# A change to a kernel

A Trainium2 kernel in raw Bass. Each change is traced through the code before it is run; then its result is given, and at the end why.

## The inputs

From the reference program:

~~~python
kernel_name = 'mk_seq_postln_d1_jaxref_r4_d4c86f'
_drawn_inputs = setup_inputs
def setup_inputs(seed: int=0):
    np.random.seed(seed)
    _w = jnp.asarray
    def _L0_attn_setup():
        import jax, jax.numpy as jnp
        import numpy as np
        B, T, D = (2, 512, 1024)
        H = 32
        HKV = 1
        HD = D // H
        key = jax.random.key(seed)
        ks = jax.random.split(key, 9)
        s = lambda fan_in: 1.0 / np.sqrt(fan_in)
        return {'x': jax.random.normal(ks[0], (B, T, D), dtype=jnp.float32), 'wq_w': jax.random.normal(ks[1], (H * HD, D), dtype=jnp.float32) * s(D), 'wq_b': jax.random.normal(ks[2], (H * HD,), dtype=jnp.float32) * 0.02, 'wk_w': jax.random.normal(ks[3], (HKV * HD, D), dtype=jnp.float32) * s(D), 'wk_b': jax.random.normal(ks[4], (HKV * HD,), dtype=jnp.float32) * 0.02, 'wv_w': jax.random.normal(ks[5], (HKV * HD, D), dtype=jnp.float32) * s(D), 'wv_b': jax.random.normal(ks[6], (HKV * HD,), dtype=jnp.float32) * 0.02, 'wo_w': jax.random.normal(ks[7], (D, H * HD), dtype=jnp.float32) * s(H * HD), 'wo_b': jax.random.normal(ks[8], (D,), dtype=jnp.float32) * 0.02}
    _L0_attn_in = _L0_attn_setup()
    def _L0_ffn_setup():
        import jax, jax.numpy as jnp
        import numpy as np
        FP8_MAX = 448.0
        EPS = 1e-12
        key = jax.random.key(seed)
        kx, kw = jax.random.split(key)
        x = jax.random.normal(kx, (8, 512, 1024), dtype=jnp.float32)
        weight = jax.random.normal(kw, (1024, 1024), dtype=jnp.float32) * 0.02
        return {'x': x, 'weight': weight}
    _L0_ffn_in = _L0_ffn_setup()
    _d = {'L0_attn_x': _L0_attn_in['x'], 'L0_attn_wq_w': _L0_attn_in['wq_w'], 'L0_attn_wq_b': _L0_attn_in['wq_b'], 'L0_attn_wk_w': _L0_attn_in['wk_w'], 'L0_attn_wk_b': _L0_attn_in['wk_b'], 'L0_attn_wv_w': _L0_attn_in['wv_w'], 'L0_attn_wv_b': _L0_attn_in['wv_b'], 'L0_attn_wo_w': _L0_attn_in['wo_w'], 'L0_attn_wo_b': _L0_attn_in['wo_b'], 'L0_ffn_weight': _L0_ffn_in['weight']}
    _x0 = _d['L0_attn_x']
    _d['L0_attn_x'] = jax.random.normal(jax.random.fold_in(jax.random.key(seed), 1), (2, 2048, 1024), dtype=_x0.dtype)
    del _x0
    return _d
def setup_inputs(seed=0):
    import zlib
    import numpy as np
    out = dict(_drawn_inputs(seed))
    spreads = {}
    factors = {'L0_attn_wq_b': 31.818, 'L0_attn_wk_b': 64.0, 'L0_attn_wo_b': 3.015}
    for name, (base, spread) in spreads.items():
        noise = np.random.default_rng([zlib.crc32(name.encode()), seed]).standard_normal(out[name].shape)
        drawn = base * np.exp(spread * noise) if base else spread * noise
        out[name] = jnp.asarray(drawn.astype(out[name].dtype))
    for name, factor in factors.items():
        out[name] = (out[name] * factor).astype(out[name].dtype)
    return out
~~~

## The kernel

This version passes the check below. Parts that the changes do not touch are left out, as marked.

~~~python
from contextlib import ExitStack
import concourse.bass as bass
from concourse import mybir
F32 = mybir.dt.float32
F32R = mybir.dt.float32r
BF16 = mybir.dt.bfloat16
I32 = mybir.dt.int32
ALU = mybir.AluOpType
ACT = mybir.ActivationFunctionType
AX = mybir.AxisListType
RMAX = bass.bass_isa.ReduceOp.max
P = 128
FP8_MAX = 448.0
SCALE_EPS = 1e-12
LN_EPS = 1e-5
EXP_SAFE = 60.0
MASKED = -3.0e38
def build(nc, x_t, x, w_qkv, b_qkv, w_o, b_o, w_f, out, B, T, H):
    D = x.shape[1]
    HD = D // H
    KT = D // P
    NB = 512
    TB = B * T // NB
    JB = T // NB
    QT = NB // P
    TT = T // P
    TILES = B * TT
    HG = P // HD
    G = H // HG
    MT = G + 1
    NH = D // 512
    SR = 3 * HD
    SM = SR + 2
    SCALE = float(HD) ** -0.5
    SAFE_NORMS = (EXP_SAFE / SCALE) ** 2
    SLOTS = QT
    TILES_KEPT = 4
    REPS = HD // HG
    FIXED = 4 + HG
    LN = 8
    LN2 = 6
    assert HG == 4 and NH == 2 and TB == KT and G == 2 * QT and JB % 2 == 0 and TT % 2 == 0 and TILES % 4 == 0
    q_hi_d = nc.dram_tensor("q_hi_d", (TB, H * HD, NB), F32).ap()
    q_lo_d = nc.dram_tensor("q_lo_d", (TB, H * HD, NB), F32).ap()
    max_d = nc.dram_tensor("max_d", (2, TB, H, NB), F32).ap()
    wf_sim_d = nc.dram_tensor("wf_sim_d", (P, KT, D), F32).ap()
    x1_d = nc.dram_tensor("x1_d", (TILES, P, D), F32).ap()
    x_tiles = x.rearrange("(n p) d -> n p d", p=P)
    out_tiles = out.rearrange("(n p) d -> n p d", p=P)
    ctx = ExitStack()
    def sem(name):
        return ctx.enter_context(nc.semaphore(name))
    with ctx:
        def sb(name, shape, dt=F32, stack=ctx):
            return stack.enter_context(nc.sbuf_tensor(name, shape, dt))
        ident = sb("ident", [P, P])
        amax_x = sb("amax_x", [P, TILES])
# ... lines 58 to 65 left out
        moments = sb("moments", [P, 2, 4])
# ... lines 67 to 76 left out
            bias = sb("bias", [P, MT], F32, s)
# ... lines 78 to 92 left out
        with ExitStack() as s:
# ... lines 94 to 100 left out
            s.enter_context(nc.sbuf_tensor("wo_stage_rest", [P, 2 * D - 2 * P], F32))
# ... lines 102 to 114 left out
            res = sb("res", [P, 2, D], F32, s)
            q_st = [t[:].rearrange("p h (c n) -> p (h c) n", n=P) for t in (q_st0, q_st1, q_st2)]
        with ExitStack() as s:
            wf_hi = sb("wf_hi", [P, KT, D], F32R, s)
            s.enter_context(nc.sbuf_tensor("bo_place", [P, D], F32))
            wf_lo = sb("wf_lo", [P, KT, D], F32R, s)
            s.enter_context(nc.sbuf_tensor("res_place", [P, D], F32))
# ... lines 122 to 129 left out
        bank = ctx.enter_context(nc.psum_tensor("bank", [P, 8, 512], F32))
        Y_BANK, DEN_BANK, KV_BANK = 7, 6, 6
# ... lines 132 to 179 left out
        pv_done = sem("pv_done")
        acc_done = sem("acc_done")
        den_done = sem("den_done")
        den_read = sem("den_read")
        spread_done = sem("spread_done")
        pv_moved = sem("pv_moved")
        att_ready = sem("att_ready")
        att_hi_cut = sem("att_hi_cut")
        att_cut = sem("att_cut")
        y_done = sem("y_done")
        y_read = sem("y_read")
        res_in = [sem("res_in0"), sem("res_in1")]
        ln1 = sem("ln1")
        x1_sent = [sem("x1_sent0"), sem("x1_sent1")]
        piece_in = sem("piece_in")
        piece_clip = sem("piece_clip")
        piece_sent = sem("piece_sent")
        wf_in = [sem(f"wf_in{k}") for k in range(KT)]
        scale_steps = sem("scale_steps")
        wf_hi_cut, wf_cut = sem("wf_hi_cut"), sem("wf_cut")
        g_all = sem("g_all")
        x1_in = [sem(f"x1_in{i}") for i in range(4)]
        sim_ready = sem("sim_ready")
        t_done = sem("t_done")
        t_hi = sem("t_hi")
        t_lo = sem("t_lo")
# ... lines 206 to 209 left out
        PAIR = 2 * (TT + 1)
        pairs = [(b, k) for b in range(B) for k in range(TT // 2)]
        tiles = [(b, i) for b, k in pairs for i in (TT - 1 - k, k)]
        groups = []
        for p in range(len(pairs)):
            a, c = 2 * p, 2 * p + 1
            if p < len(pairs) - 1:
                groups += [(a, 0), (c, 0), (a, 1), (c, 1)]
            else:
                groups += [(a, 0), (a, 1), (c, 0), (c, 1)]
        lengths = [tiles[q][1] + 1 for q, u in groups]
        begins = [sum(lengths[:n]) for n in range(len(groups))]
        steps = [(n, t) for n in range(len(groups)) for t in range(lengths[n])]
        STEPS = len(steps)
        SLOTS_OVER = 14
        den_at = []
        for n in range(len(groups)):
            at = begins[n] + lengths[n] + 1
            den_at.append(max(at, den_at[-1] + 4) if n else at)
        group_of_den = {at: n for n, at in enumerate(den_at)}
        group_of_end = {begins[n] + lengths[n] - 1: n for n in range(len(groups))}
        last_group = {q: n for n, (q, u) in enumerate(groups)}
        def places(q):
            p, second = divmod(q, 2)
            if p < len(pairs) - 2:
                names = (21, 24, 29, 30, 32, 37, 38, 40, 42) if second else (4, 7, 12, 13, 15, 20, 21, 23, 25)
                base = (p + 1) * PAIR
            elif p == len(pairs) - 2:
                names = (17, 20, 23, 24, 26, 29, 30, 32, 33) if second else (4, 7, 10, 11, 13, 16, 17, 19, 20)
                base = (p + 1) * PAIR
            else:
                names = (39, 40, 40, 41, 40, 40, 41, 42, 43) if second else (30, 33, 34, 35, 36, 37, 38, 39, 40)
                base = p * PAIR
            return [base + at for at in names]
        def at_place(name):
            return {places(q)[name]: q for q in range(TILES)}
        SPLIT, HALF0, HALF0_END, SUM0, HALF1, HALF1_END, SUM1, SCALE_ROW, LARGEST = range(9)
        split_at, sum0_at, sum1_at = at_place(SPLIT), at_place(SUM0), at_place(SUM1)
        scale_at, largest_at = at_place(SCALE_ROW), at_place(LARGEST)
        fillers = {}
        for q in range(TILES):
            at = places(q)
            for half, first, last in ((0, at[HALF0], at[HALF0_END]), (1, at[HALF1], at[HALF1_END])):
                for place in range(first, last + 1):
                    fillers.setdefault(place, []).append((q, half, place - first, last - first + 1))
        PIECE_EVERY, PIECE_CLIP = 6, 4
        def tile_row(q):
            return tiles[q][0] * TT + tiles[q][1]
        def key_tile(s):
            n, t = steps[s]
            b, i = tiles[groups[n][0]]
            return b * TT + (i if t == 0 else t - 1)
        def attended(n):
            q, u = groups[n]
            return flat(att[:, q % TILES_KEPT, u * HG:(u + 1) * HG])
        def y_bank(q, half):
            return DEN_BANK if q == TILES - 1 and half == 1 else Y_BANK
        def wait_apart(eng, semaphore, value):
            eng.wait_ge(semaphore, value)
            eng.sem_inc(passed, 1)
        def one(ap):
            return ap.rearrange("p a n -> p (a n)")
        def flat(ap):
            return ap.rearrange("p k n -> p (k n)")
        block = ctx.enter_context(nc.Block())
        @block.sync
        def _(sp):
            sp.dma_start(bias[:], b_qkv).then_inc(b_in, 16)
            def load_w(m):
                if m >= 2:
                    sp.wait_ge(w_cut, m - 1)
                sp.dma_start(w_stage[:, m % 2], w_qkv[:, m]).then_inc(w_in[m % 2], 16)
# ... lines 282 to 304 left out
            def part_of(n):
                q, u = groups[n]
                b, i = tiles[q]
                return b * JB + i // QT, slice(u * H // 2, (u + 1) * H // 2), slice(i % QT * P, (i % QT + 1) * P)
            def load_queries(n):
                tb, heads, cols = part_of(n)
                for rows, src in ((0, q_hi_h), (HD, q_lo_h), (2 * HD, q_hi_h)):
                    sp.dma_start(q_st[n % 3][rows:rows + HD].bitcast(F32), src[tb, :, heads, cols]).then_inc(q_in[n % 3], 16)
            def load_maxima(n):
                tb, heads, cols = part_of(n)
                sp.dma_start(q_st[n % 3][SR:SM].bitcast(F32), max_d[:, tb, heads, cols]).then_inc(q_in[n % 3], 16)
# ... lines 316 to 356 left out
            for s in range(STEPS + SLOTS_OVER):
# ... lines 358 to 364 left out
                if k < KT:
                    if place == 0:
                        if k >= 1:
                            sp.wait_ge(piece_sent, 16 * k)
                        sp.dma_start(piece[:], w_f[:, k]).then_inc(piece_in, 16)
                    if place == PIECE_CLIP + 1:
                        sp.wait_ge(piece_clip, 2 * k + 2)
                        sp.dma_start(wf_sim_d[:, k], piece[:]).then_inc(piece_sent, 16)
                if s in split_at:
                    q = split_at[s]
                    if q >= 2:
                        sp.wait_ge(x1_sent[q % 2], 16 * (q // 2))
                        sp.wait_ge(ln1, (q - 1) * LN)
                    sp.dma_start(res[:, q % 2], x_tiles[tile_row(q)]).then_inc(res_in[q % 2], 16)
                if s - 1 in scale_at:
                    q = scale_at[s - 1]
                    sp.wait_ge(ln1, q * LN + LN - 1)
                    sp.dma_start(x1_d[tile_row(q)], res[:, q % 2]).then_inc(x1_sent[q % 2], 16)
            sp.wait_ge(spread_done, len(groups))
            sp.wait_ge(piece_sent, 16 * KT)
            for k in range(KT):
                sp.dma_start(wf[:, k], wf_sim_d[:, k]).then_inc(wf_in[k], 16)
            sp.wait_ge(x1_sent[1], 16 * 4)
            for r in range(4):
                sp.dma_start(x1[:, r], x1_d[r]).then_inc(x1_in[r], 16)
            for i in range(2):
                sp.wait_ge(x1_sent[i], 16 * (TILES // 2))
            with sp.Fori(1, TILES // 4) as i:
                for r in range(4):
                    sp.wait_ge(f_read, i * 4 + r + 1)
                    sp.dma_start(x1[:, r], x1_d[bass.ds(i * 4 + r, 1)].rearrange("a p d -> p (a d)")).then_inc(x1_in[r], 16)
            for i in range(2):
                sp.wait_ge(y_sent[i], 16 * (TILES // 2 + 1))
        @block.gpsimd
        def _(pool):
# ... lines 400 to 420 left out
            nc.gpsimd.affine_select(out=spread[:].rearrange("p c (h d) -> p (c h) d", d=HD), in_=spread[:].rearrange("p c (h d) -> p (c h) d", d=HD),
                                    compare_op=ALU.not_equal, fill=1.0, base=0, pattern=[[-REPS, QT * HG], [0, HD]], channel_multiplier=1).then_inc(fixed, 1)
            def inverse_deviation(moments, done, before):
                wait_apart(pool, done, before + (NH + 1))
                nc.gpsimd.tensor_scalar(moments[:, 1:2], moments[:, 1:2], LN_EPS, None, ALU.add).then_inc(done, 1)
                wait_apart(pool, done, before + (NH + 2))
                nc.gpsimd.tensor_tensor(moments[:, 2:3], moments[:, 1:2], exponent[:], ALU.pow).then_inc(done, 1)
            def shift_of(moments, done, before):
                wait_apart(pool, done, before + (NH + 3))
                nc.gpsimd.tensor_scalar(moments[:, 3:4], moments[:, 0:1], moments[:, 2:3], -1.0, ALU.mult, ALU.mult).then_inc(done, 1)
            def cut_x(i, r):
                tb = i * 2 + r
                wait_apart(pool, qkv_done, tb * MT + MT)
                if r == 1:
                    pool.wait_ge(w_cut, MT)
                for half in range(2):
                    k = slice(half * KT // 2, (half + 1) * KT // 2)
                    u = tb * 2 + half
                    wait_apart(pool, xt_in, u * 16 + 16)
                    nc.gpsimd.tensor_copy(xt_hi[:, r, k], xt_raw[:, k]).then_inc(xt_hi_cut, 1)
                    pool.wait_ge(xt_hi_cut, u + 1)
                    nc.gpsimd.tensor_tensor(xt_lo[r][:, k], xt_raw[:, k], xt_hi[:, r, k].bitcast(F32), ALU.subtract).then_inc(xt_cut, 1)
# ... lines 443 to 457 left out
            nc.gpsimd.memset(share[:].bitcast(F32), 2.0 / P).then_inc(fixed, 1)
            for s in range(STEPS + SLOTS_OVER):
                if s < STEPS and steps[s][1] == 0:
                    for p in range(2):
                        pool.wait_ge(p_done, 2 * s + p + 3)
                        tri = prob[:, s % SLOTS, 2 * p:2 * p + 2].rearrange("p g (a n) -> p (g a) n", n=P)
                        nc.gpsimd.affine_select(out=tri, in_=tri, compare_op=ALU.is_ge, fill=0.0, base=0,
                                                pattern=[[0, 2 * HG], [1, P]], channel_multiplier=-1).then_inc(masked, 1)
                if s in split_at:
                    q = split_at[s]
                    pool.wait_ge(att_hi_cut, q + 1)
                    nc.gpsimd.tensor_tensor(att_lo[:], att[:, q % TILES_KEPT], att_hi[:].bitcast(F32), ALU.subtract).then_inc(att_cut, 1)
                if s in sum1_at:
                    q = sum1_at[s]
                    inverse_deviation(moments[:, q % 2], ln1, q * LN)
                    shift_of(moments[:, q % 2], ln1, q * LN)
            pool.wait_ge(scale_steps, 1)
            nc.gpsimd.partition_all_reduce(small[:, 9:10], small[:, 8:9], P, RMAX).then_inc(g_all, 1)
            pool.wait_ge(scale_steps, 4)
            pool.wait_ge(sim_ready, 2)
            def clip(i, r):
                n = i * 4 + r
                pool.wait_ge(x1_in[r % 4], i * 16 + 16 * (r // 4 + 1))
                wait_apart(pool, t_done, n + 1)
                nc.gpsimd.tensor_scalar(x_sim[:, r % 2], x1[:, r % 4], small[:, 14:15], FP8_MAX, ALU.mult, ALU.min).then_inc(sim_ready, 1)
                wait_apart(pool, sim_ready, n * 2 + 1)
                nc.gpsimd.tensor_scalar(x_sim[:, r % 2], x_sim[:, r % 2], -FP8_MAX, None, ALU.max).then_inc(sim_ready, 1)
            clip(0, 1)
            with pool.Fori(0, TILES // 4 - 1) as i:
# ... lines 487 to 495 left out
        def _(act):
# ... lines 497 to 513 left out
            def send(tb, m):
                act.wait_ge(lo_cut, tb * G + (m + 3))
                rows = slice(m * P, (m + 1) * P)
                act.dma_start(q_hi_d[bass.ds(tb, 1), rows].rearrange("a p n -> p (a n)"), part_hi[:, m % 2].bitcast(F32)).then_inc(part_sent[m % 2], 16)
                act.dma_start(q_lo_d[bass.ds(tb, 1), rows].rearrange("a p n -> p (a n)"), part_lo[:, m % 2].bitcast(F32)).then_inc(part_sent[m % 2], 16)
            def add_bias(tb, m, at):
                act.wait_ge(qkv_done, tb * MT + (at + 1 + 2 * MT))
                if m == G:
                    nc.scalar.activation(one(kv[:, bass.ds(tb, 1)]), bank[:, KV_BANK], ACT.Identity, bias=bias[:, m:m + 1]).then_inc(raw_ready, 1)
                else:
                    u = tb * G + m
                    act.wait_ge(lo_cut, u + 1)
                    nc.scalar.activation(raw[:, m % 2], bank[:, m % 2], ACT.Identity, bias=bias[:, m:m + 1]).then_inc(raw_ready, 1)
                    act.wait_ge(norm_done, u + 1)
                    nc.scalar.activation(sq[:, m % 2], bank[:, m % 2], ACT.Square, bias=bias[:, m:m + 1]).then_inc(sq_ready, 1)
            with act.Fori(0, TB - 1) as tb:
                for m in range(MT):
# ... lines 531 to 533 left out
            def square_keys(tb):
                act.wait_ge(centred, tb // JB + 1)
                if tb >= 2:
                    act.wait_ge(k_norm_done, tb - 1)
                nc.scalar.activation(k_square[0:HD, tb % 2], kv[0:HD, tb], ACT.Square).then_inc(k_sq, 1)
            def upper_wo(k):
                act.wait_ge(wo_in[k % 4], 16 * (k // 4 + 1))
                nc.scalar.activation(wo_hi[:, k], wo_stage[:, k % 4], ACT.Copy).then_inc(wo_hi_cut, 1)
# ... lines 542 to 554 left out
            with act.If(needed == 1):
                act.sem_inc(m_sent, 32 * JB)
                with act.Fori(0, B) as b:
                    with act.Fori(0, H) as h:
                        act.wait_ge(m_lo_cut, b * H + h + 2)
                        for c, part in ((0, max_hi), (1, max_lo)):
                            for j in range(JB):
                                act.dma_start(max_d[c].rearrange("t h (q p) -> (t h) q p", p=P)[bass.ds(b * (JB * H) + j * H + h, 1)].rearrange("a q p -> (a q) p"),
                                              part[j * QT:(j + 1) * QT].bitcast(F32)).then_inc(m_sent, 16)
            act.wait_ge(bo_in, 16)
            nc.scalar.activation(bo_parts[:], piece[:], ACT.Copy).then_inc(bo_cut, 1)
            for s in range(STEPS + SLOTS_OVER):
                if s < STEPS:
                    act.wait_ge(pv_done, s + 1)
                    act.wait_ge(acc_done, s + 1)
                    for p in range(2):
                        act.wait_ge(s_done, 2 * s + p + 2)
                        nc.scalar.activation(prob[:, s % SLOTS, 2 * p:2 * p + 2], bank[:, 2 * p:2 * p + 2], ACT.Exp, scale=SCALE).then_inc(p_done, 1)
                if s - 2 in group_of_end:
                    n = group_of_end[s - 2]
                    q = groups[n][0]
                    if n == 0:
                        for sent in part_sent:
                            act.wait_ge(sent, 32 * (TB * G // 2 + 1))
                    act.wait_ge(pv_done, s - 1 + SLOTS)
                    if q >= TILES_KEPT:
                        act.wait_ge(att_cut, q - TILES_KEPT + 1)
                    nc.scalar.activation(attended(n), bank[:, 4 + n % 2], ACT.Copy).then_inc(pv_moved, 1)
                if s in split_at:
                    q = split_at[s]
                    act.wait_ge(att_ready, last_group[q] + 3)
                    act.wait_ge(y_done, 2 * q)
                    nc.scalar.activation(att_hi[:], att[:, q % TILES_KEPT], ACT.Copy).then_inc(att_hi_cut, 1)
                if s in scale_at:
                    q = scale_at[s]
                    act.wait_ge(ln1, q * LN + LN - 2)
                    nc.scalar.activation(res[:, q % 2], res[:, q % 2], ACT.Identity, bias=moments[:, q % 2, 3:4], scale=moments[:, q % 2, 2:3]).then_inc(ln1, 1)
            act.wait_ge(y_done, 2 * TILES)
            for k in range(KT):
                act.wait_ge(wf_in[k], 16)
                nc.scalar.activation(wf_hi[:, k], wf[:, k], ACT.Copy).then_inc(wf_hi_cut, 1)
            def upper(r, n):
                act.wait_ge(t_done, n + 3)
                act.wait_ge(f_done, n + 1)
                nc.scalar.activation(xs_hi[:, r % 2].rearrange("p k n -> p (k n)"),
                                     bank[:, 2 * (r % 2):2 * (r % 2) + 2].rearrange("p k n -> p (k n)"), ACT.Copy).then_inc(t_hi, 1)
            def store(r, n):
                act.wait_ge(ln2, n * LN2 + 6)
                act.dma_start(out_tiles[bass.ds(n, 1)].rearrange("a p d -> p (a d)"), y2[:, r % 2]).then_inc(y_sent[r % 2], 16)
# ... lines 604 to 614 left out
        def _(dve):
            def moments_of(z, stats, moments, done, before):
                for h in range(NH):
                    nc.vector.bn_stats(stats[:, h], z[:, h * 512:(h + 1) * 512]).then_inc(done, 1)
                wait_apart(dve, done, before + NH)
                nc.vector.bn_aggr(moments[:, 0:2], stats[:]).then_inc(done, 1)
            def normalise(z, moments, done, before):
                dve.wait_ge(done, before + (NH + 3))
                nc.vector.tensor_scalar(z, z, moments[:, 0:1], moments[:, 2:3], ALU.subtract, ALU.mult).then_inc(done, 1)
            dve.sem_inc(wf_tile_read, 1)
            dve.sem_inc(norm_read, 2)
# ... lines 626 to 630 left out
            def lower_x(half):
                k = slice(half * KT // 2, (half + 1) * KT // 2)
                dve.wait_ge(xt_hi_cut, half + 1)
                nc.vector.tensor_tensor(xt_lo[0][:, k], xt_raw[:, k], xt_hi[:, 0, k].bitcast(F32), ALU.subtract).then_inc(xt_cut, 1)
# ... lines 635 to 642 left out
            def norm(tb, m):
                dve.wait_ge(norm_done, tb * G + (m + 3))
                nc.vector.reduce_max(norms[:, bass.ds(tb, 1), m:m + 1].rearrange("p a b -> p (a b)"), bank[:, 2 + m % 2], AX.X).then_inc(norm_read, 1)
            def cut_queries(tb, m, at):
                u = tb * G + m
                dve.wait_ge(raw_ready, tb * MT + (at + 3))
                dve.wait_ge(part_sent[m % 2], tb * (16 * G) + 32 * (m // 2 + 1))
                nc.vector.tensor_copy(part_hi[:, m % 2], raw[:, m % 2]).then_inc(hi_cut, 1)
                dve.wait_ge(hi_cut, u + 1)
                nc.vector.tensor_tensor(part_lo[:, m % 2], raw[:, m % 2], part_hi[:, m % 2].bitcast(F32), ALU.subtract).then_inc(lo_cut, 1)
                if m >= 1:
                    norm(tb, m - 1)
                if m == 1:
                    dve.wait_ge(wf_tile_in, tb * 16 + 16)
                    nc.vector.tensor_reduce(amax_w[:, bass.ds(tb, 1)], wf_tile[:], AX.X, ALU.max, apply_absolute_value=True).then_inc(wf_tile_read, 1)
            def sum_keys(tb, at):
                dve.wait_ge(raw_ready, tb * MT + (at + 3))
                nc.vector.reduce_sum(centre_part[0:SR, bass.ds(tb, 1)], one(kv[0:SR, bass.ds(tb, 1)]), AX.X).then_inc(k_summed, 1)
            with dve.Fori(0, TB - 1) as tb:
                for m in range(G):
# ... lines 663 to 665 left out
            def centre_keys(b):
                keys = kv[0:SR, b * JB:(b + 1) * JB]
                dve.wait_ge(k_summed, TB + 2 * b)
                nc.vector.reduce_sum(centre[0:SR, b:b + 1], centre_part[0:SR, b * JB:(b + 1) * JB], AX.X).then_inc(k_summed, 1)
                dve.wait_ge(k_summed, TB + 2 * b + 1)
                nc.vector.tensor_scalar(centre[0:SR, b:b + 1], centre[0:SR, b:b + 1], 1.0 / T, None, ALU.mult).then_inc(k_summed, 1)
                dve.wait_ge(k_summed, TB + 2 * b + 2)
                nc.vector.tensor_scalar(keys, keys, centre[0:SR, b:b + 1], None, ALU.subtract).then_inc(centred, 1)
            def lower_keys(pair):
                blocks = slice(2 * pair, 2 * pair + 2)
                dve.wait_ge(k_hi_cut, pair + 1)
                nc.vector.tensor_tensor(keys[2 * HD:SR, blocks], kv[2 * HD:SR, blocks], keys[2 * HD:SR, blocks].bitcast(F32), ALU.subtract).then_inc(k_lo_cut, 1)
            def key_norm(tb):
                dve.wait_ge(k_norm_done, tb + 1)
                nc.vector.reduce_max(norms[:, tb, G:MT], bank[:, 6 + tb % 2], AX.X).then_inc(k_norm_read, 1)
            def lower_wo(k):
                dve.wait_ge(wo_hi_cut, k + 1)
                nc.vector.tensor_tensor(wo_lo[:, k], wo_stage[:, k % 4], wo_hi[:, k].bitcast(F32), ALU.subtract).then_inc(wo_cut, 1)
# ... lines 684 to 703 left out
            dve.wait_ge(bound_steps, 1)
            nc.vector.tensor_reduce(small[:, 0:1], norms[:, :, 0:G], AX.XY, ALU.max).then_inc(bound_steps, 1)
            nc.vector.tensor_reduce(small[0:HD, 1:2], one(norms[0:HD, :, G:MT]), AX.X, ALU.max).then_inc(bound_steps, 1)
            nc.vector.tensor_reduce(small[:, 2:3], amax_w[:], AX.X, ALU.max).then_inc(bound_steps, 1)
            dve.wait_ge(bound_all, 1)
            nc.vector.tensor_tensor(small[:, 6:7], small[:, 3:4], small[:, 4:5], ALU.mult).then_inc(bound_steps, 1)
            dve.wait_ge(bound_steps, 5)
            nc.vector.tensor_scalar(flag[:], small[:, 6:7], SAFE_NORMS, None, ALU.is_gt).then_inc(flag_ready, 1)
            nc.vector.tensor_scalar(small[:, 13:14], small[:, 5:6], SCALE_EPS, None, ALU.max).then_inc(bound_steps, 1)
            dve.wait_ge(bound_steps, 6)
            nc.vector.reciprocal(small[:, 17:18], small[:, 13:14]).then_inc(bound_steps, 1)
# ... lines 715 to 720 left out
            with dve.If(needed == 1):
# ... lines 722 to 724 left out
                with dve.Fori(0, B) as b:
                    with dve.Fori(0, H) as h:
                        n = b * H + h
                        for q in range(TT):
                            scores = bank[:, 4 * (q % 2):4 * (q % 2) + 4].rearrange("p a n -> p (a n)")[:, 0:(q + 1) * P]
                            dve.wait_ge(m_s_done, n * TT + (q + 1))
                            nc.vector.reduce_max(row_max[:, q:q + 1], scores, AX.X).then_inc(m_s_read, 1)
                        dve.wait_ge(m_turned, n + 3)
                        dve.wait_ge(m_sent, n * (32 * JB) + 32 * JB)
                        nc.vector.tensor_copy(max_hi[:], bank[0:TT, 0, 0:P]).then_inc(m_hi_cut, 1)
                        dve.wait_ge(m_hi_cut, n + 1)
                        nc.vector.tensor_tensor(max_lo[:], bank[0:TT, 0, 0:P], max_hi[:].bitcast(F32), ALU.subtract).then_inc(m_lo_cut, 1)
            def invert(n):
                dve.wait_ge(den_done, n + 3)
                nc.vector.reciprocal(r_den[:], bank[:, DEN_BANK, 0:P]).then_inc(den_read, 1)
            def normalise_group(n):
                dve.wait_ge(spread_done, n + 1)
                dve.wait_ge(pv_moved, n + 3)
                nc.vector.tensor_tensor(attended(n), attended(n), bank[:, DEN_BANK], ALU.mult).then_inc(att_ready, 1)
            def add_residual(q, half):
                cols = slice(half * 512, (half + 1) * 512)
                dve.wait_ge(y_done, 2 * q + half + 1)
                dve.wait_ge(res_in[q % 2], 16 * (q // 2 + 1))
                nc.vector.tensor_tensor(res[:, q % 2, cols], bank[:, y_bank(q, half)], res[:, q % 2, cols], ALU.add).then_inc(y_read, 1)
            dve.wait_ge(bo_cut, 1)
            nc.vector.tensor_tensor(bo_parts[P // 2:P], piece[P // 2:P], bo_parts[P // 2:P].bitcast(F32), ALU.subtract).then_inc(bo_cut, 1)
            for s in range(STEPS + SLOTS_OVER):
                if s < STEPS:
# ... lines 753 to 755 left out
                        dve.wait_ge(den_done, n + 1)
                    if t == 0 and lengths[n] == 1:
                        dve.wait_ge(masked, 2 * n + 2)
                        nc.vector.tensor_copy(acc[:, n % 2], new).then_inc(acc_done, 1)
                    elif t == 1:
                        dve.wait_ge(masked, 2 * n + 2)
                        dve.wait_ge(p_done, 2 * s + 4)
                        nc.vector.tensor_tensor(acc[:, n % 2], prob[:, (s - 1) % SLOTS], new, ALU.add).then_inc(acc_done, 2)
                    elif t > 1:
                        dve.wait_ge(p_done, 2 * s + 4)
                        dve.wait_ge(acc_done, s + SLOTS)
                        nc.vector.tensor_tensor(acc[:, n % 2], acc[:, n % 2], new, ALU.add).then_inc(acc_done, 1)
                if s - 1 in group_of_den:
                    invert(group_of_den[s - 1])
                if s - 3 in group_of_den:
                    normalise_group(group_of_den[s - 3])
                k, place = divmod(s, PIECE_EVERY)
                if k < KT and place == PIECE_CLIP:
                    dve.wait_ge(piece_in, 16 * (k + 1))
                    nc.vector.tensor_scalar(piece[:], piece[:], small[:, 15:16], FP8_MAX, ALU.mult, ALU.min).then_inc(piece_clip, 1)
                    dve.wait_ge(piece_clip, 2 * k + 1)
                    nc.vector.tensor_scalar(piece[:], piece[:], -FP8_MAX, None, ALU.max).then_inc(piece_clip, 1)
                if s in sum0_at:
                    add_residual(sum0_at[s], 0)
                if s in sum1_at:
                    q = sum1_at[s]
                    add_residual(q, 1)
                    dve.wait_ge(y_read, 2 * q + 2)
                    moments_of(res[:, q % 2], stats[:, q % 2], moments[:, q % 2], ln1, q * LN)
                if s in largest_at:
                    q = largest_at[s]
                    dve.wait_ge(ln1, q * LN + LN - 1)
                    nc.vector.tensor_reduce(amax_x[:, q:q + 1], res[:, q % 2], AX.X, ALU.max, apply_absolute_value=True).then_inc(ln1, 1)
            dve.wait_ge(ln1, LN * TILES)
            nc.vector.tensor_reduce(small[:, 8:9], amax_x[:], AX.X, ALU.max).then_inc(scale_steps, 1)
            dve.wait_ge(g_all, 1)
            nc.vector.tensor_scalar(small[:, 12:13], small[:, 9:10], SCALE_EPS, None, ALU.max).then_inc(scale_steps, 1)
            dve.wait_ge(scale_steps, 2)
            nc.vector.reciprocal(small[:, 16:17], small[:, 12:13]).then_inc(scale_steps, 1)
            dve.wait_ge(scale_steps, 3)
            nc.vector.tensor_scalar(small[:, 14:15], small[:, 16:17], FP8_MAX, None, ALU.mult).then_inc(scale_steps, 1)
            dve.wait_ge(scale_steps, 4)
            dve.wait_ge(x1_in[0], 16)
            nc.vector.tensor_scalar(x_sim[:, 0], x1[:, 0], small[:, 14:15], FP8_MAX, ALU.mult, ALU.min).then_inc(sim_ready, 1)
            dve.wait_ge(sim_ready, 1)
            nc.vector.tensor_scalar(x_sim[:, 0], x_sim[:, 0], -FP8_MAX, None, ALU.max).then_inc(sim_ready, 1)
            nc.vector.tensor_tensor(small[:, 18:19], small[:, 14:15], small[:, 15:16], ALU.mult).then_inc(scale_steps, 1)
            dve.wait_ge(scale_steps, 5)
            nc.vector.reciprocal(small[:, 19:20], small[:, 18:19]).then_inc(scale_steps, 1)
            def lower_wf(k):
                dve.wait_ge(wf_hi_cut, k + 1)
                nc.vector.tensor_tensor(wf_lo[:, k], wf[:, k], wf_hi[:, k].bitcast(F32), ALU.subtract).then_inc(wf_cut, 1)
            def lower(r, n):
                dve.wait_ge(t_hi, n + 1)
                dve.wait_ge(f_done, n + 1)
                nc.vector.tensor_tensor(xs_lo[:, r % 2].rearrange("p k n -> p (k n)"),
                                        bank[:, 2 * (r % 2):2 * (r % 2) + 2].rearrange("p k n -> p (k n)"),
                                        xs_hi[:, r % 2].rearrange("p k n -> p (k n)").bitcast(F32), ALU.subtract).then_inc(t_lo, 1)
            def finish(i, r, n):
                s = r % 2
                z = y2[:, s]
                dve.wait_ge(f_done, n + 3)
                dve.wait_ge(y_sent[s], i * 32 + 16 * (r // 2 + 1))
                nc.vector.scalar_tensor_tensor(out=z, in0=bank[:, 4 + 2 * s:4 + 2 * s + NH].rearrange("p a n -> p (a n)"), scalar=small[:, 19:20],
                                               in1=x1[:, r], op0=ALU.mult, op1=ALU.add).then_inc(f_read, 1)
                dve.wait_ge(f_read, n + 5)
                moments_of(z, stats2[:, s], moments2[:, s], ln2, n * LN2)
                normalise(z, moments2[:, s], ln2, n * LN2)
# ... lines 824 to 838 left out
        def _(pe):
            THREE = ((0, 0), (1, 0), (0, 1))
# ... lines 841 to 848 left out
            def norm(tb, m):
                pe.wait_ge(sq_ready, tb * G + (m + 3))
                pe.wait_ge(norm_read, tb * G + (m + 1))
                nc.tensor.matmul(bank[:, 2 + m % 2], head_sum[:], sq[:, m % 2], start=True, stop=True).then_inc(norm_done, 1)
            def project(tb, r, m):
                pe.wait_ge(w_cut, m + 1)
# ... lines 855 to 859 left out
                for k in range(KT):
                    if k % (KT // 2) == 0:
                        pe.wait_ge(xt_cut, tb * 2 + (2 + k // (KT // 2) + 1))
                    for a, c in THREE:
                        last = nc.tensor.matmul(dst, (w_hi, w_lo)[a][:, m, k], (xt_hi[:, r], xt_lo[r])[c][:, k],
                                                start=(k == 0 and a == c == 0), stop=(k == KT - 1 and c == 1))
                last.then_inc(qkv_done, 1)
            def project_block(tb, r):
                for m in range(MT):
                    project(tb, r, m)
                    if m >= 1:
                        norm(tb, m - 1)
# ... lines 872 to 875 left out
            def turn_values():
                pe.wait_ge(raw_ready, (TB - 1) * MT + 3)
                for tt in range(TILES):
                    tb, q = tt // QT, tt % QT
                    last = nc.tensor.transpose(bank[:, 4 + tt // (TILES // 2), tt % (TILES // 2) * HD:(tt % (TILES // 2) + 1) * HD],
                                               kv[SR:P, tb, q * P:(q + 1) * P], ident[SR:P, SR:P])
                last.then_inc(v_turned, 1)
            def key_norm(tb):
                pe.wait_ge(k_sq, tb + 1)
                if tb >= 2:
                    pe.wait_ge(k_norm_read, tb - 1)
                nc.tensor.matmul(bank[:, 6 + tb % 2], head_sum[0:HD, :], k_square[0:HD, tb % 2], start=True, stop=True).then_inc(k_norm_done, 1)
# ... lines 888 to 900 left out
            with pe.If(needed == 1):
                pe.sem_inc(m_turned, 2)
                with pe.Fori(0, B) as b:
                    with pe.Fori(0, H // 2) as hp:
                        for r in range(2):
                            n = b * H + r + hp * 2
                            pe.wait_ge(m_q_in[r], b * (48 * H // 2) + hp * 48 + 48)
                            for q in range(TT):
# ... lines 909 to 912 left out
                                for c in range(q // 4 + 1):
# ... lines 914 to 917 left out
                                    if own:
                                        last = nc.tensor.matmul(dst[:, width - P:width], ident_bf[:], mask_bf[:], start=False, stop=True)
                                last.then_inc(m_s_done, 1)
                            pe.wait_ge(m_s_read, n * TT + (TT + 2))
                            nc.tensor.transpose(bank[0:TT, 0, 0:P], row_max[:], ident[:]).then_inc(m_turned, 1)
            pe.wait_ge(fixed, FIXED + 1)
            pe.wait_ge(k_lo_cut, TB // 2)
            pe.wait_ge(v_copied, 1)
            def half_projection(q, half, part, parts):
                todo = [(k, a, c) for k in range(KT) for a, c in THREE]
                cols = slice(half * 512, (half + 1) * 512)
                dst = bank[:, y_bank(q, half)]
                if part == 0:
                    pe.wait_ge(wo_cut, KT)
                    pe.wait_ge(bo_cut, 2)
                    pe.wait_ge(att_cut, q + 1)
                    if y_bank(q, half) == Y_BANK:
                        pe.wait_ge(y_read, 2 * q + half)
                    else:
                        pe.wait_ge(att_ready, len(groups) + 2)
                    nc.tensor.matmul(dst, share[:], bo_parts[:, cols], start=True, stop=False, skip_group_check=True)
                for at in range(len(todo) * part // parts, len(todo) * (part + 1) // parts):
                    k, a, c = todo[at]
                    last = nc.tensor.matmul(dst, (att_hi, att_lo)[a][:, k], (wo_hi, wo_lo)[c][:, k, cols],
                                            start=False, stop=(at == len(todo) - 1), skip_group_check=True)
                if part == parts - 1:
                    last.then_inc(y_done, 1)
            def scores(s):
                n, t = steps[s]
                if t == 0:
                    pe.wait_ge(q_in[n % 3], 64 * (n // 3 + 1))
                queries = q_st[n % 3].rearrange("p (a g) n -> p a g n", g=HG)
                k = key_tile(s)
                for p in range(2):
                    pe.wait_ge(p_done, 2 * s + p + 1)
                    for g in (2 * p, 2 * p + 1):
                        last = nc.tensor.matmul(bank[:, g].rearrange("p (a n) -> p a n", n=P), keys[:, k // QT, k % QT * P:(k % QT + 1) * P], queries[:, :, g], start=True, stop=True)
                    last.then_inc(s_done, 1)
            def weigh_values(s):
                n, t = steps[s]
                if t == 0:
                    pe.wait_ge(pv_moved, n + 1)
                    pe.wait_ge(masked, 2 * n + 2)
                pe.wait_ge(p_done, 2 * s + 4)
                k = key_tile(s)
                for g in range(HG):
                    last = nc.tensor.matmul(bank[g * HD:(g + 1) * HD, 4 + n % 2], v_t[:, k // QT, k % QT], prob[:, s % SLOTS, g],
                                            start=(t == 0), stop=(t == lengths[n] - 1), skip_group_check=True)
                last.then_inc(pv_done, 1)
            def denominators(n):
                pe.wait_ge(att_ready, n + 2)
                pe.wait_ge(acc_done, begins[n] + lengths[n] + SLOTS)
                for g in range(HG):
                    for c in range(QT):
                        last = nc.tensor.matmul(bank[c * HD:(c + 1) * HD, DEN_BANK, 0:P], head_col[:, g], acc[:, n % 2, g, c * P:(c + 1) * P],
                                                start=(g == 0), stop=(g == HG - 1), skip_group_check=True)
                last.then_inc(den_done, 1)
            def spread_out(n):
                pe.wait_ge(den_read, n + 1)
                for c in range(QT):
                    last = nc.tensor.matmul(bank[:, DEN_BANK, c * P:(c + 1) * P], spread[:, c], r_den[:], start=True, stop=True)
                last.then_inc(spread_done, 1)
            for s in range(-1, STEPS + SLOTS_OVER):
                if s + 1 < STEPS:
                    scores(s + 1)
                if 1 <= s <= STEPS:
                    weigh_values(s - 1)
                if s in group_of_den:
                    denominators(group_of_den[s])
                if s - 3 in group_of_den:
                    spread_out(group_of_den[s - 3])
                for q, half, part, parts in fillers.get(s, []):
                    half_projection(q, half, part, parts)
            def turn(r, n):
                pe.wait_ge(sim_ready, n * 2 + 2)
                pe.wait_ge(t_lo, n + 1)
                for k in range(KT):
                    last = nc.tensor.transpose(bank[:, 2 * (r % 2) + k // 4, (k % 4) * P:(k % 4 + 1) * P], x_sim[:, r % 2, k * P:(k + 1) * P], ident[:])
                last.then_inc(t_done, 1)
            def product(r, n):
                pe.wait_ge(t_lo, n + 3)
                pe.wait_ge(f_read, n + 3)
                for h in range(NH):
                    cols = slice(h * 512, (h + 1) * 512)
                    for k in range(KT):
                        pe.wait_ge(wf_cut, k + 1)
                        for a, c in THREE:
                            last = nc.tensor.matmul(bank[:, 4 + 2 * (r % 2) + h], (xs_hi, xs_lo)[a][:, r % 2, k], (wf_hi, wf_lo)[c][:, k, cols],
                                                    start=(k == 0 and a == c == 0), stop=(k == KT - 1 and c == 1))
                last.then_inc(f_done, 1)
            pe.wait_ge(y_read, 2 * TILES)
            turn(0, 0)
            with pe.Fori(0, TILES // 4 - 1) as i:
# ... lines 1011 to 1019 left out
HEADS = 32
def kernel(L0_attn_x, L0_attn_wq_w, L0_attn_wq_b, L0_attn_wk_w, L0_attn_wk_b, L0_attn_wv_w, L0_attn_wv_b,
# ... lines 1022 to 1026 left out
    B, T, D = x.shape
    kt = D // P
    def by_partition(w):
        return np.ascontiguousarray(w.reshape(kt, P, -1).transpose(1, 0, 2))
# ... lines 1031 to 1044 left out
    aps = {n: nc.dram_tensor(n, a.shape, mybir.dt.from_np(a.dtype), kind="ExternalInput").ap() for n, a in arrays.items()}
    out = nc.dram_tensor("out", (B * T, D), F32, kind="ExternalOutput").ap()
# ... lines 1047 to 1050 left out
~~~

## The check

Each version is built for the chip and then run in the instruction-level simulator with its race detector on. The run must end, and the outputs must be finite and agree with the reference within bounds. A version can fail by a data race, a semaphore race, a deadlock, NaN or inf, wrong values, a read of memory that it has not written, or a refusal by the build. The simulator fills memory that was never written with NaN and refuses most reads of bytes that still belong to an earlier tile.

## Change 1, to the kernel above

~~~diff
--- before.py
+++ after.py
@@ -221,37 +221,41 @@
         begins = [sum(lengths[:n]) for n in range(len(groups))]
         steps = [(n, t) for n in range(len(groups)) for t in range(lengths[n])]
         STEPS = len(steps)
-        SLOTS_OVER = 14
+        BATCHES = STEPS // 2
+        BATCHES_OVER = 5
+        SLOTS_OVER = 2 * BATCHES_OVER
         den_at = []
         for n in range(len(groups)):
-            at = begins[n] + lengths[n] + 1
-            den_at.append(max(at, den_at[-1] + 4) if n else at)
+            at = (begins[n] + lengths[n] + 2) // 2
+            den_at.append(max(at, den_at[-1] + 2) if n else at)
         group_of_den = {at: n for n, at in enumerate(den_at)}
-        group_of_end = {begins[n] + lengths[n] - 1: n for n in range(len(groups))}
+        moved_at = {}
+        for n in range(len(groups)):
+            moved_at.setdefault((begins[n] + lengths[n] - 1) // 2 * 2 + 3, []).append(n)
         last_group = {q: n for n, (q, u) in enumerate(groups)}
         def places(q):
             p, second = divmod(q, 2)
             if p < len(pairs) - 2:
-                names = (21, 24, 29, 30, 32, 37, 38, 40, 42) if second else (4, 7, 12, 13, 15, 20, 21, 23, 25)
+                names = (21, 24, 30, 30, 32, 38, 38, 39, 44, 45) if second else (4, 6, 12, 12, 14, 20, 20, 22, 27, 28)
                 base = (p + 1) * PAIR
             elif p == len(pairs) - 2:
-                names = (17, 20, 23, 24, 26, 29, 30, 32, 33) if second else (4, 7, 10, 11, 13, 16, 17, 19, 20)
+                names = (17, 20, 24, 24, 26, 30, 30, 32, 36, 37) if second else (4, 6, 10, 10, 12, 16, 16, 18, 22, 23)
                 base = (p + 1) * PAIR
             else:
-                names = (39, 40, 40, 41, 40, 40, 41, 42, 43) if second else (30, 33, 34, 35, 36, 37, 38, 39, 40)
+                names = (39, 40, 40, 40, 40, 40, 40, 40, 41, 42) if second else (31, 34, 34, 34, 36, 36, 36, 37, 40, 41)
                 base = p * PAIR
             return [base + at for at in names]
         def at_place(name):
             return {places(q)[name]: q for q in range(TILES)}
-        SPLIT, HALF0, HALF0_END, SUM0, HALF1, HALF1_END, SUM1, SCALE_ROW, LARGEST = range(9)
-        split_at, sum0_at, sum1_at = at_place(SPLIT), at_place(SUM0), at_place(SUM1)
+        SPLIT, HALF0, HALF0_END, SUM0, HALF1, HALF1_END, SUM1, DEVIATION, SCALE_ROW, LARGEST = range(10)
+        split_at, sum0_at, sum1_at, deviation_at = at_place(SPLIT), at_place(SUM0), at_place(SUM1), at_place(DEVIATION)
         scale_at, largest_at = at_place(SCALE_ROW), at_place(LARGEST)
         fillers = {}
         for q in range(TILES):
             at = places(q)
             for half, first, last in ((0, at[HALF0], at[HALF0_END]), (1, at[HALF1], at[HALF1_END])):
-                for place in range(first, last + 1):
-                    fillers.setdefault(place, []).append((q, half, place - first, last - first + 1))
+                for place in range(first // 2, last // 2 + 1):
+                    fillers.setdefault(place, []).append((q, half, place - first // 2, (last - first) // 2 + 1))
         PIECE_EVERY, PIECE_CLIP = 6, 4
         def tile_row(q):
             return tiles[q][0] * TT + tiles[q][1]
@@ -467,8 +471,8 @@
                     q = split_at[s]
                     pool.wait_ge(att_hi_cut, q + 1)
                     nc.gpsimd.tensor_tensor(att_lo[:], att[:, q % TILES_KEPT], att_hi[:].bitcast(F32), ALU.subtract).then_inc(att_cut, 1)
-                if s in sum1_at:
-                    q = sum1_at[s]
+                if s in deviation_at:
+                    q = deviation_at[s]
                     inverse_deviation(moments[:, q % 2], ln1, q * LN)
                     shift_of(moments[:, q % 2], ln1, q * LN)
             pool.wait_ge(scale_steps, 1)
@@ -570,13 +574,12 @@
                     for p in range(2):
                         act.wait_ge(s_done, 2 * s + p + 2)
                         nc.scalar.activation(prob[:, s % SLOTS, 2 * p:2 * p + 2], bank[:, 2 * p:2 * p + 2], ACT.Exp, scale=SCALE).then_inc(p_done, 1)
-                if s - 2 in group_of_end:
-                    n = group_of_end[s - 2]
+                for n in moved_at.get(s, []):
                     q = groups[n][0]
                     if n == 0:
                         for sent in part_sent:
                             act.wait_ge(sent, 32 * (TB * G // 2 + 1))
-                    act.wait_ge(pv_done, s - 1 + SLOTS)
+                    act.wait_ge(pv_done, begins[n] + lengths[n] + SLOTS)
                     if q >= TILES_KEPT:
                         act.wait_ge(att_cut, q - TILES_KEPT + 1)
                     nc.scalar.activation(attended(n), bank[:, 4 + n % 2], ACT.Copy).then_inc(pv_moved, 1)
@@ -765,10 +768,10 @@
                         dve.wait_ge(p_done, 2 * s + 4)
                         dve.wait_ge(acc_done, s + SLOTS)
                         nc.vector.tensor_tensor(acc[:, n % 2], acc[:, n % 2], new, ALU.add).then_inc(acc_done, 1)
-                if s - 1 in group_of_den:
-                    invert(group_of_den[s - 1])
-                if s - 3 in group_of_den:
-                    normalise_group(group_of_den[s - 3])
+                if s % 2 == 0 and s // 2 in group_of_den:
+                    invert(group_of_den[s // 2])
+                if s % 2 == 0 and s // 2 - 1 in group_of_den:
+                    normalise_group(group_of_den[s // 2 - 1])
                 k, place = divmod(s, PIECE_EVERY)
                 if k < KT and place == PIECE_CLIP:
                     dve.wait_ge(piece_in, 16 * (k + 1))
@@ -977,17 +980,24 @@
                 for c in range(QT):
                     last = nc.tensor.matmul(bank[:, DEN_BANK, c * P:(c + 1) * P], spread[:, c], r_den[:], start=True, stop=True)
                 last.then_inc(spread_done, 1)
-            for s in range(-1, STEPS + SLOTS_OVER):
-                if s + 1 < STEPS:
-                    scores(s + 1)
-                if 1 <= s <= STEPS:
-                    weigh_values(s - 1)
-                if s in group_of_den:
-                    denominators(group_of_den[s])
-                if s - 3 in group_of_den:
-                    spread_out(group_of_den[s - 3])
-                for q, half, part, parts in fillers.get(s, []):
+            def between(u):
+                if u in group_of_den:
+                    denominators(group_of_den[u])
+                if u - 1 in group_of_den:
+                    spread_out(group_of_den[u - 1])
+                for q, half, part, parts in fillers.get(u, []):
                     half_projection(q, half, part, parts)
+            for u in range(BATCHES):
+                scores(2 * u)
+                between(u)
+                scores(2 * u + 1)
+                if u >= 1:
+                    weigh_values(2 * u - 2)
+                    weigh_values(2 * u - 1)
+            weigh_values(STEPS - 2)
+            weigh_values(STEPS - 1)
+            for u in range(BATCHES, BATCHES + BATCHES_OVER):
+                between(u)
             def turn(r, n):
                 pe.wait_ge(sim_ready, n * 2 + 2)
                 pe.wait_ge(t_lo, n + 1)
~~~

### Trace

1. The diff, hunk by hunk.
- Constants: `BATCHES = STEPS // 2`, `BATCHES_OVER = 5`, and `SLOTS_OVER` goes from 14 to 10. `den_at` now counts batches; `moved_at` replaces `group_of_end`. PSUM banks 4, 5 and 6 are affected.
- `places`: new tuples with a tenth name, `DEVIATION`; `fillers` is keyed by batch. Touches `ln1`, `y_done`, `y_read`, `res` and `moments`.
- Pool: `inverse_deviation` and `shift_of` move from `sum1_at` to `deviation_at`.
- ACT: the move of `attended(n)` runs from `moved_at`, with the wait `begins[n] + lengths[n] + SLOTS`.
- DVE: `invert` at slot 2u, `normalise_group` at slot 2u+2.
- PE: the loop becomes `scores(2u)`, `between(u)`, `scores(2u+1)`, then two `weigh_values`. A tail of five `between` calls follows.
- The left-out lines of kernel and project do not include any of these hunks.

2. Sizes. B=2, T=2048, D=1024, H=32, so HD=32, QT=4, TT=16, TILES=32, HG=4. There are 16 pairs and PAIR=34. Each pair gives 2(16-k) + 2(k+1) = 34 steps, so STEPS=544 and BATCHES=272, with no odd step left over. Slots run 0..553 and batches 0..276.

3. Can the score/exp/value ring block? `exp(s)` waits `pv_done >= s+1`. With the start value of 4 implied by `acc_done, s + SLOTS` and its neighbours, that is the value product of step s-4. `scores(2u+1)` needs `exp(2u)`, which needs `weigh_values(2u-4)`, issued in batch u-1. First trip: u=0 issues scores 0 and 1 with no weigh. Last trip: u=271 issues scores 542 and 543 and weighs 540 and 541; the two calls after the loop weigh 542 and 543. The ring advances.

4. Does each move follow its weigh? With end e, the move is at slot `e//2*2+3`. For e=15 that is slot 17; `weigh_values(15)` comes in batch 8 after `scores(17)`, and the ACT waits for count 20 = 15+1+4. Ends 32 and 33 both map to slot 35, and the list keeps both. The last end, 543, maps to 545, inside 553. Bank 4+n%2 is guarded by `pv_moved, n + 1`: group 2 starts at step 17, is weighed in batch 9, and group 0 was moved at ACT slot 17, before exp(18), so no cycle arises.

5. Denominators. `den_at` begins 9, 11, 17, 19, 25, 27. For n=0, `between(9)` waits for the accumulation of step 15, done in DVE slot 15. DVE slot 18 inverts, `between(10)` spreads, and DVE slot 20 normalises, after the move at slot 17. For n=2, e=32: den 17, normalise slot 36, move slot 35. `denominators` waits `att_ready, n + 2`, so bank 6 is free of the previous group. The last group has e=543, den 273, spread 274, normalise slot 548. These all exist in the tail.

6. Projection in an ordinary pair, first tile: half 0 occupies batches 3..6 past the base and its sum is DVE slot 12, after the last part in `between(6)`. Half 1 occupies 7..10, sum at 20. `y_read, 2 * q + half` orders bank 7. Second tile: batches 12..15 and 16..19, sums at 30 and 38. ACT's split of the next tile at 34+4=38 waits `y_done, 2 * q`, met by `between(19)`, which follows only `scores(38)`; exp(38) precedes the split. No cycle. `att_hi` and `att_lo` are rewritten only after that wait.

7. The one semaphore `ln1` is shared by all tiles at eight increments each: two `bn_stats`, one `bn_aggr`, three on the pool, one scaling on ACT, one maximum on DVE. Every wait uses the base `q * LN`, which assumes tile q-1 has reached all eight before tile q reaches its first threshold. Does DVE's program order still put LARGEST(q-1) before SUM1(q)? Ordinary pairs: first tile LARGEST 28 against second SUM1 38; second LARGEST 45, which is 11 past the next base, against next SUM1 20. Into pair 14: 11 against 16. Inside pair 14: 23 against 30. All hold.

8. The boundary between pair 14 and pair 15. Pair 14 has base (14+1)*34 = 510 and pair 15 has base 15*34 = 510, so the names compare directly. Tile 29 is `(17, 20, 24, 24, 26, 30, 30, 32, 36, 37)`: SUM1 540, DEVIATION 542, SCALE_ROW 546, LARGEST 547. Tile 30 is `(31, 34, 34, 34, 36, 36, 36, 37, 40, 41)`: SUM1 546, DEVIATION 547. DVE therefore reaches tile 30's moments at slot 546, one slot before tile 29's maximum. The former tuples had LARGEST 33 against SUM1 38.

9. Count `ln1` at DVE slot 546. Tiles 0..28 give 232. Tile 29 can give 3 from its moments, 3 from the pool and 1 from ACT: 239. Tile 30's two `bn_stats` give 241. Next comes `wait_apart(dve, done, before + NH)` with before = 240, so the wait is for 242. The missing increment is the tile 29 `tensor_reduce` into `amax_x`, later in this same DVE stream.

10. Can another increment supply it? The pool's next one, tile 30's deviation, waits `before + (NH + 1)` = 243. ACT's tile 30 scaling at slot 550 waits 246. SP and PE only wait on `ln1` or do not use it. A hidden start value of 1 does not fit: the check `ln1, LN * TILES` and the wait for exactly NH after two `bn_stats` would then release early. So DVE stops at 241 of 242.

11. The same fault recurs at the next boundary: tile 30 has LARGEST 551 while tile 31 has SUM1 550. It is not reached.

12. Does a semaphore race appear as well? SP's wait at slot 547 is `ln1 >= 29*8+7 = 239`, meant for ACT's scaling. Tile 30's `bn_stats` could fill that count if the scaling were late, because nothing orders DVE slot 546 after ACT slot 546. In likely timing the scaling comes first: ACT needs only the last move and an old count, while DVE waits for tile 30's second projection in `between(273)`. This race is possible; the stop is certain.

13. Weighing. Batching, bank reuse, the tail range and the group moves close. The forecast is a deadlock: DVE waits for `ln1` 242 ahead of its own increment, on every schedule. The pool then waits for 243, and the final phase never starts. A semaphore race report is the less certain alternative.

Verdict before the run: it deadlocks (chance of passing: 3 in 100).

### Result

The version failed with a semaphore race.

~~~text
SemaphoreRace: DVE (I-8599) increments semaphore 173:ln1 from 239 to 240 and is not ordered after Pool (I-1499)'s wait for it >= 236, which can be met by Pool (I-1497) (incremented it to 236) and also by this update: on hardware the wait may pass after either.
~~~

## Trying a fix

Steps 8 and 9 found this. The DVE increment from 239 to 240 is tile 30's first `bn_stats`, ahead of tile 29's maximum; Pool's wait for 236 is tile 29's 29*8+4. Both LARGEST places must precede the next SUM1; step 11's tile 30/31 inversion needs mending too.

~~~diff
--- before.py
+++ after.py
@@ -240,8 +240,8 @@
                 base = (p + 1) * PAIR
             elif p == len(pairs) - 2:
-                names = (17, 20, 24, 24, 26, 30, 30, 32, 36, 37) if second else (4, 6, 10, 10, 12, 16, 16, 18, 22, 23)
+                names = (17, 20, 24, 24, 26, 30, 30, 32, 34, 35) if second else (4, 6, 10, 10, 12, 16, 16, 18, 22, 23)
                 base = (p + 1) * PAIR
             else:
-                names = (39, 40, 40, 40, 40, 40, 40, 40, 41, 42) if second else (31, 34, 34, 34, 36, 36, 36, 37, 40, 41)
+                names = (39, 40, 40, 40, 40, 40, 40, 40, 41, 42) if second else (31, 34, 34, 34, 36, 36, 36, 37, 38, 39)
                 base = p * PAIR
             return [base + at for at in names]
~~~

Tile 29's maximum moves to slot 545, before tile 30's moments at 546; tile 30's moves to 549, before tile 31's at 550. Each maximum waits for ACT's scaling, hence for the pool's steps, so later `bn_stats` increments follow every counted one. SCALE_ROW stays after DEVIATION and SP's sends still precede reuse of `res`. The earlier waits on ACT and DVE need only already issued projections. A fault elsewhere in the batching, or in left-out lines, could still have been hidden. Chance of passing: 88 in 100.

The patched version passed the check.

The run confirms that the simulator no longer reports the race, and the trace's stop is gone from the code; the patched version was not run on a chip. The patch cures the fault and keeps the batching. It gives up slots between deviation and scaling: four become two for tile 29, three become one for tile 30. Both tuples changed at once, so neither is proven alone. "Both LARGEST places must precede the next SUM1" holds while one `ln1` counts all eight steps of both tiles. Separate semaphores for scaling and maximum alone would end the stop but not the reported race: Pool's waits for its own earlier steps would still stand on `ln1`, where the early `bn_stats` could meet them.

## Why change 1 failed

The rule that decides is that of a wait for at least a count. An increment it did not count is safe if ordered after the wait, or after the increments that it counted. Tile 30's `bn_stats` has neither order: the last Pool result it depends on is `att_cut` for tile 30, from slot 541, ahead of the deviation at 542.

The passing kernel was protected by LARGEST 543 before SUM1 548, the maximum waiting for the scaling.

A chip would be harmed (not run): by the code's count, `ln1` stops at 241 while DVE waits for 242.

The trace in hindsight. Steps 12 and 13 went wrong. Step 8 had found the crossing and step 9 the stop at 241 of 242, and both counts hold. But step 12 tested the early `bn_stats` only against SP's wait for 239, argued from "likely timing", and called the race merely "possible"; step 13 called it "less certain".

The Pool waits for 236 and 237 in `inverse_deviation` and `shift_of`, which count Pool's own increments, were never tested against it. Following `add_residual` back through `y_done` to `pe.wait_ge(att_cut, q + 1)` ends at Pool slot 541, while those waits stand at 542. The race is therefore in the ordering itself, whatever the timing. It also comes first: the increment to 240 precedes `wait_apart(dve, done, before + NH)`, where DVE would block.

The stop that the trace named is absent from the patched version: tile 29's maximum at slot 545 comes before tile 30's moments at 546.

To carry over. When a reschedule lets one tile's increments overtake another's on a shared counting semaphore, check, for every earlier-tile wait on every engine, that an ordering path leads to the early increment from the wait or from the increments that it counted, and do so before following the count to a later stall.
